# A change to a kernel

A Trainium2 kernel in raw Bass. Each change is traced through the code before it is run; then its result is given, and at the end why.

## The inputs

From the reference program:

~~~python
kernel_name = 'mk_conv_seq_d4_conv_nchw256_r2_3ae6a3'
~~~

The reference program's inputs, by name, type and shape:

~~~text
x: float32 [4, 128, 96, 96]
L0_conv_mag_w: float32 [128, 128]
L0_conv_mag_b: float32 [128]
L0_conv_phase_w: float32 [256, 256]
L0_conv_phase_b: float32 [256]
L0_conv_mag_gamma: float32 [128]
L0_conv_mag_beta: float32 [128]
L0_conv_mag_mean: float32 [128]
L0_conv_mag_var: float32 [128]
L0_conv_phase_gamma: float32 [256]
L0_conv_phase_beta: float32 [256]
L0_conv_phase_mean: float32 [256]
L0_conv_phase_var: float32 [256]
L0_conv_alpha: float32 [1]
L1_conv_cv1_w: float32 [64, 128]
L1_conv_cv1_b: float32 [64]
L1_conv_scale_w: float32 [1, 64, 1, 1]
L1_conv_in_proj_w: float32 [128, 64]
L1_conv_conv_w: float32 [64, 1, 3, 3]
L1_conv_conv_b: float32 [64]
L1_conv_x_proj_w: float32 [4, 10, 64]
L1_conv_dt_w: float32 [4, 64, 8]
L1_conv_dt_b: float32 [4, 64]
L1_conv_A_logs: float32 [256, 1]
L1_conv_Ds: float32 [256]
L1_conv_ln_g: float32 [64]
L1_conv_ln_b: float32 [64]
L1_conv_out_proj_w: float32 [64, 64]
L1_conv_cv2_w: float32 [128, 64]
L1_conv_cv2_b: float32 [128]
L2_conv_cpe1_w: float32 [128, 1, 3, 3]
L2_conv_cpe1_b: float32 [128]
L2_conv_n1_g: float32 [128]
L2_conv_n1_b: float32 [128]
L2_conv_inproj_w: float32 [128, 128]
L2_conv_inproj_b: float32 [128]
L2_conv_actproj_w: float32 [128, 128]
L2_conv_actproj_b: float32 [128]
L2_conv_dwc_w: float32 [128, 1, 3, 3]
L2_conv_dwc_b: float32 [128]
L2_conv_qk_w: float32 [128, 256]
L2_conv_qk_b: float32 [256]
L2_conv_lepe_w: float32 [128, 1, 3, 3]
L2_conv_lepe_b: float32 [128]
L2_conv_outproj_w: float32 [128, 128]
L2_conv_outproj_b: float32 [128]
L2_conv_cpe2_w: float32 [128, 1, 3, 3]
L2_conv_cpe2_b: float32 [128]
L2_conv_n2_g: float32 [128]
L2_conv_n2_b: float32 [128]
L2_conv_fc1_w: float32 [128, 512]
L2_conv_fc1_b: float32 [512]
L2_conv_fc2_w: float32 [512, 128]
L2_conv_fc2_b: float32 [128]
L3_conv_weight: float32 [128, 128, 3, 3]
~~~

## The kernel

This version passes the check below. Parts that the changes do not touch are left out, as marked.

~~~python
from contextlib import ExitStack
import numpy as np
import concourse.bass as bass
from concourse import mybir
F32 = mybir.dt.float32
BF16 = mybir.dt.bfloat16
ACT = mybir.ActivationFunctionType
ALU = mybir.AluOpType
ds = bass.ds
P = 128
CM = 64
ROWS = 8
HALF = ROWS // 2
BANK = 512
CREDIT = 3
# ... lines 16 to 18 left out
TAPS = [(0, 0), (0, -1), (0, 1), (-1, 0), (1, 0), (-1, -1), (-1, 1), (1, -1), (1, 1)]
TERM_TAPS = (1, 2)
VECTOR_TAPS = (3, 4, 5, 6)
CHAIN = 1 + len(TERM_TAPS) + len(VECTOR_TAPS)
# ... lines 23 to 30 left out
def pipelined(eng, count, stages):
    deepest = max(lag for lag, _ in stages)
    def step(t, parity, whole):
        for lag, stage in stages:
            if whole or 0 <= t - lag < count:
                stage(t - lag, (parity - lag) % 2)
    start = min(deepest + 1, count)
    pairs = (count - 1 - start) // 2
    for t in range(start):
        step(t, t % 2, False)
    if pairs >= 2:
        with eng.Fori(0, pairs, 1) as k:
            for u in range(2):
                step(2 * k + (start + u), (start + u) % 2, True)
        start += 2 * pairs
    for t in range(start, count + deepest):
        step(t, t % 2, False)
def build(nc, t, out):
    B, _, S, _ = t["x"].shape
    NB = S // ROWS
    N = S * S
    BLK = ROWS * S
    HC = HALF * S
    SP = S + 2
    NT = BLK // P
    REGION = max(SP * SP, 25 * BLK // 2)
# ... lines 57 to 63 stand in the diff
        return i * (NB * each) + (b * each + step)
    def landed(i, b, p):
        return i * (8 * NB) + (b * 8 + (16 - 8 * p))
    ctx = ExitStack()
    with ctx:
        def sb(name, shape, dt=F32):
            return ctx.enter_context(nc.sbuf_tensor(name, shape, dt))
        def sem(name):
            return ctx.enter_context(nc.semaphore(name))
# ... lines 73 to 78 stand in the diff
        def padded(k):
            return R[k][:, 0:SP * SP].rearrange("p (h w) -> p h w", w=SP)
        def flat(k, b):
            return R[k][:, ds(BLK * b, BLK)]
# ... lines 83 to 89 stand in the diff
            return R[k][:, n * BLK:(n + 1) * BLK]
        def halves(ap):
            return ap.rearrange("p (a c) -> p a c", a=2)
        def by_rows(ap):
            return ap.rearrange("p (a r w) -> p a r w", a=2, w=S)
        names = {}
        def mat(name, cols=P, rows=P, dt=F32):
            names[name] = sb("m_" + name, [rows, cols], dt)
            return names[name]
# ... lines 99 to 106 left out
        same_half = mat("same_half")
        dwl1 = mat("dwl1")
        w_dt = [mat(f"w_dt{n}") for n in range(2)]
        w_B = [mat(f"w_B{n}") for n in range(2)]
        w_C = [mat(f"w_C{n}") for n in range(2)]
# ... lines 112 to 121 stand in the diff
        kv, kv_rot, kmean = mat("kv"), mat("kv_rot"), mat("kmean")
# ... lines 123 to 132 stand in the diff
            at[name] = width
            width += groups[name] if name in groups else 1
        host_width = at[CHIP_COLS[0]]
        cols = sb("cols", [P, width])
        def col(name, n=0, rows=slice(0, P)):
            return cols[rows, at[name] + n:at[name] + n + 1]
        def tap_weight(conv, tap):
            return col("taps", 9 * convs.index(conv) + tap_column(tap))
# ... lines 141 to 152 stand in the diff
            block_signals.append((s, owner))
            return s
        setup_loaded = sem("setup_loaded")
        late_loaded = sem("late_loaded")
        setup_vec = sem("setup_vec")
        setup_act = sem("setup_act")
        setup_pe = sem("setup_pe")
        ready = sem("ready")
# ... lines 161 to 172 left out
        b_act = signal("b_act", "a")
        c_sets = []
# ... lines 175 to 186 left out
        d_norm = signal("d_norm", "v")
        d_gate = signal("d_gate", "g")
# ... lines 189 to 195 stand in the diff
        e2_conv = signal("e2_conv", "p")
        e2_sum = signal("e2_sum", "v")
# ... lines 198 to 220 left out
        f2_log = signal("f2_log", "a")
        f2_z = signal("f2_z", "a")
# ... lines 223 to 230 stand in the diff
        f2_out = signal("f2_out", "p")
# ... lines 232 to 238 stand in the diff
        g_fc2 = signal("g_fc2", "p")
        g_x3 = signal("g_x3", "v")
# ... lines 241 to 252 left out
        borders = sem("borders")
        term_done = {n: sem(f"term_done{n}") for n in TERM_TAPS}
        tap_done = [sem(f"tap_done{n}") for n in range(CHAIN)]
# ... lines 256 to 265 left out
        def all_done(eng, i, *signals):
            eng.wait_ge(ready, 1)
            for s in signals:
                k = 4 if s is g_fc1 or s is g_gelu else 1
                eng.wait_ge(s, i * (NB * k) + (NB + CREDIT) * k)
# ... lines 271 to 276 left out
        xp_r = R[1][0:RANK, 0:4 * P]
        dt_r = R[1][0:RANK, 512:512 + 4 * P]
        bc_r = R[1][0:2, 1024:1024 + 4 * P]
        half_ones = R[1][0:2, 1536:1664]
        ones_row = R[1][0:1, 1664:1792]
# ... lines 282 to 287 stand in the diff
        loads = [
            (ident[:, :], t["c_ident"]), (cen128[:, :], t["c_cen128"]), (avg128[:, :], t["c_avg128"]),
# ... lines 290 to 302 left out
        for conv in shifted:
            for q in range(4):
                c0 = at["taps"] + 9 * convs.index(conv) + 6 * (q % 2)
# ... lines 306 to 312 left out
        for sweep in range(2):
# ... lines 314 to 320 left out
        def by_row(ap):
            return ap.rearrange("p (r w) -> p r w", w=S)
        def is_first(b):
            return isinstance(b, int) and b == 0
        def following(b):
            return b if isinstance(b, int) and b == NB - 1 else b + 1
# ... lines 327 to 342 left out
        def shifted_rows(p):
            return work[:, 6 * BLK + p * REP:6 * BLK + (p + 1) * REP]
# ... lines 345 to 357 left out
        def sweep_block(sweep, b):
            return b if sweep == 0 else b * (-1) + (NB - 1)
        block = ctx.enter_context(nc.Block())
        @block.sync
        def _(sp):
# ... lines 363 to 369 left out
            sp.wait_ge(ready, 1)
            with sp.Fori(0, B, 1) as i:
                def load_x(b, p):
                    sp.wait_ge(l0_high, done(i, b - 2))
                    sp.dma_start(x_tile[p], t["x"][ds(i, 1), :, ds(ROWS * b, ROWS), :]
                                 .rearrange("a c h w -> (a c) (h w)")).then_inc(x_in[p], 16)
                def load_tok_table(b, p):
                    sp.wait_ge(f1_kc, done(i, b - 2))
# ... lines 378 to 395 stand in the diff
                    sp.dma_start(R[3][:, 2 * p * BLK:(2 * p + 2) * BLK],
                                 t["tab_ch"][ds(b, 1), :, :].rearrange("a p n -> (a p) n")).then_inc(f2_tab[p], 16)
                def store(b, p):
                    sp.wait_ge(h_scale, done(i, b))
                    sp.dma_start(out[ds(i, 1), :, ds(ROWS * b, ROWS), :].rearrange("a c h w -> (a c) (h w)"),
# ... lines 401 to 406 stand in the diff
                    load_shifted(b, b)
                all_done(sp, i, f1_kv)
                for b in range(2):
                    load_ch_table(b, b)
                pipelined(sp, NB - 2, [(0, lambda b, p: load_ch_table(b + 2, p)), (0, lambda b, p: load_shifted(b + 2, p))])
                pipelined(sp, NB, [(0, store)])
            for p in range(2):
                sp.wait_ge(h_store[p], 16 + B * NB // 2 * 16)
        @block.gpsimd
        def _(g):
            credit(g, "g")
            g.wait_ge(ready, 1)
            with g.Fori(0, B, 1) as i:
# ... lines 420 to 427 left out
                def first_sum(b, p):
# ... lines 429 to 431 left out
                    g.tensor_tensor(tile(4 + p), tile(p), tile(2 + p), ALU.add).then_inc(b_taps[0], 1)
                pipelined(g, NB, [(1, first_sum)])
                for sweep in range(2):
# ... lines 435 to 441 stand in the diff
                        y = flat(3, sweep_block(sweep, b))
                        g.wait_ge(c["hc"], done(i, b))
                        g.tensor_tensor(y, y, tile(4 + p), ALU.add).then_inc(c["y"], 1)
                    if sweep == 0:
# ... lines 446 to 448 left out
                def gate(b, p):
                    z = flat(1, b)[0:CM]
                    g.wait_ge(d_norm, done(i, b))
                    g.tensor_tensor(z, tile(2 + p)[0:CM], z, ALU.mult).then_inc(d_gate, 1)
# ... lines 453 to 470 stand in the diff
                    if isinstance(b, int) and b == 0:
                        g.tensor_copy(region_tile(3, 10), tile(p)).then_inc(f1_ksum, 1)
                    else:
                        g.wait_ge(f1_ksum, done(i, b - 1))
                        g.tensor_tensor(region_tile(3, 10), region_tile(3, 10), tile(p), ALU.add).then_inc(f1_ksum, 1)
# ... lines 476 to 486 left out
                taps = [add_term("cpe2", tap) for tap in TERM_TAPS]
# ... lines 488 to 492 left out
        def _(a):
# ... lines 494 to 503 left out
            with a.Fori(0, B, 1) as i:
# ... lines 505 to 513 left out
                def silu_z(b, p):
                    a.wait_ge(a_mm, done(i, b))
                    a.activation(pad_rows(3, b, slice(CM, P), up=1), rows_of(pair(3))[CM:P], ACT.Identity,
                                 bias=col("xc_b", rows=slice(CM, P)))
# ... lines 518 to 520 left out
                def silu_u(b, p):
# ... lines 522 to 524 left out
                    a.activation(turned.rearrange("p (a r) w -> p a r w", a=2), rows_of(pair(2 * p))[CM:P], ACT.Silu,
                                 bias=col("l1_cb", rows=slice(CM, P))).then_inc(b_act, 1)
# ... lines 527 to 535 left out
                for sweep in range(2):
                    c = c_sets[sweep]
                    def soft(b, p):
# ... lines 539 to 541 left out
                        if sweep == 1 and is_first(b):
                            a.wait_ge(c_sets[0]["du"], done(i, NB - 1))
# ... lines 544 to 552 stand in the diff
                        a.wait_ge(c["step"], done(i, b))
                        a.wait_ge(c["hc" if sweep == 0 else "y"], done(i, b - 2))
                        a.activation(tile(4 + p), tile(p), ACT.Exp, scale=col(f"l1_A{sweep}")).then_inc(c["decay"], 1)
# ... lines 556 to 561 left out
                def squares(b, p):
# ... lines 563 to 565 left out
                def root(b, p):
# ... lines 567 to 573 left out
                def first_tap(conv, k, tile_of, free):
                    def stage(b, p):
                        free(b)
                        a.activation(by_row(tile_of(p)), prow(k, b), ACT.Identity, scale=tap_weight(conv, TAPS[0]),
                                     bias=col(conv + "_b")).then_inc(tap_done[0], 1)
# ... lines 579 to 585 stand in the diff
                def term(conv, n, k, used):
                    def stage(b, p):
# ... lines 588 to 594 stand in the diff
                def squares(b, p):
                    a.wait_ge(e1["yc"], done(i, b))
                    a.wait_ge(e1["tn"], done(i, b - 2))
                    a.activation(halves(tile(2 + p)), pair(2 + 2 * p), ACT.Square).then_inc(e1["sq"], 1)
                def root(b, p):
                    a.wait_ge(e1["var"], done(i, b))
# ... lines 601 to 617 stand in the diff
                    a.activation(by_row(region_tile(3, p)), prow(0, b), ACT.Copy).then_inc(f1_stage, 1)
                def key_exp(b, p):
# ... lines 620 to 641 left out
                def lepe_centre(b, p):
                    a.wait_ge(f2_lepe, done(i, b - 2))
                    a.activation(by_row(tile(4 + p)), prow(0, b), ACT.Identity, scale=tap_weight("lepe", TAPS[0]),
                                 bias=col("lepe_b")).then_inc(f2_centre, 1)
# ... lines 646 to 657 left out
                    def stage(b, p):
                        a.wait_ge(g_fc1, steps(i, b, 4, 4 * CREDIT + j + 1))
                        a.activation(halves(tile(4 + j)), pair(0), ACT.Gelu, bias=col("fc1_o", j)).then_inc(g_gelu, 1)
# ... lines 661 to 675 left out
        def _(pe):
# ... lines 677 to 692 left out
            for j in range(4):
                last = pe.matmul(psum[:, 3, 4 + j:5 + j], raw_fc1[:, P * j:P * (j + 1)], col("n2_b"), start=True, stop=True)
            last.then_inc(setup_pe, 1)
            pe.wait_ge(ready, 1)
            def product(bank, terms):
                for s in range(2):
                    for n, (weights, moving) in enumerate(terms):
                        last = pe.matmul(psum[:, bank + s, 0:HC], weights[:, :], moving(s),
                                         start=(n == 0), stop=(n == len(terms) - 1))
                return last
            def flat_rows(k, b):
                return lambda s: R[k][:, ds(BLK * b + HC * s, HC)]
            def image_rows(k, b, dh=0, dw=0):
# ... lines 706 to 713 stand in the diff
                    pe.wait_ge(l0_relu, done(i, b - 1))
                    product(0, [(ph_a, lambda s: high[p][:, 1 + HALF * s:1 + HALF * (s + 1), :]),
# ... lines 716 to 718 left out
                def xz(b, p):
# ... lines 720 to 723 left out
                    product(5, [(w_z, image_rows(0, b))]).then_inc(a_mm, 1)
                pipelined(pe, NB, [(3, xz), (0, l0)])
                def l1_conv(b, p):
                    pe.wait_ge(b_act, done(i, b - 2))
                    pe.wait_ge(b_taps[3], done(i, b))
                    product(2 * p, [(dwl1, image_rows(3, b, *scan_tap(5))), (same_half, static(tile(6 + p)))])\
                        .then_inc(b_mm, 1)
                pipelined(pe, NB, [(3, l1_conv)])
# ... lines 732 to 749 stand in the diff
                    pe.wait_ge(d_turned, done(i, b))
                    product(2 * p, [(cen64, static(tile(4 + p)))]).then_inc(d_yc, 1)
                def var(b, p):
                    pe.wait_ge(d_sq, done(i, b))
                    pe.wait_ge(d_log, done(i, b - 1))
                    product(4, [(avg128, static(tile(p)))]).then_inc(d_var, 1)
                def l1_out(b, p):
                    pe.wait_ge(d_gate, done(i, b))
                    pe.wait_ge(d_out, done(i, b - 1))
                    product(6, [(w_l1out, flat_rows(1, b))]).then_inc(d_mm, 1)
# ... lines 760 to 767 stand in the diff
                    product(2 + 2 * p, [(cen128, image_rows(1, b))]).then_inc(e1["yc"], 1)
                def var(b, p):
                    pe.wait_ge(e1["sq"], done(i, b))
                    pe.wait_ge(e1["log"], done(i, b - 1))
                    product(6, [(avg128, static(tile(2 + p)))]).then_inc(e1["var"], 1)
                all_done(pe, i, d_norm)
                pipelined(pe, NB, [(3, centre), (4, var), (1, convolve)])
                def in_act(b, p):
                    pe.wait_ge(e2_ti, done(i, b - 1))
                    pe.wait_ge(e2_act, done(i, b - 1))
# ... lines 778 to 788 stand in the diff
                    pe.wait_ge(f1_bias, done(i, b - 2))
                    pe.wait_ge(f1_vT, done(i, b - 2))
                    for n in range(NT):
                        tokens = region_tile(3, p)[:, P * n:P * (n + 1)]
                        pe.matmul(kin[:, n, 0:P], tokens, w_k[:, :], start=True, stop=True)
                        last = pe.transpose(kin[:, n, P:2 * P], tokens, ident[:, :])
                    last.then_inc(f1_mm, 1)
                def kv_sum(b, p):
# ... lines 797 to 799 left out
                    for n in range(NT):
                        first = isinstance(b, int) and b == 0 and n == 0
                        final = isinstance(b, int) and b == NB - 1 and n == NT - 1
                        last = pe.matmul(psum[:, 6, 0:2 * P], tile(4 + p)[:, P * n:P * (n + 1)], kcs(p)[:, n, :],
# ... lines 804 to 807 left out
                acc = region_tile(3, 8)
# ... lines 809 to 813 left out
                for n in range(NT):
                    last = pe.matmul(psum[:, 6, 300:301], region_tile(3, 10)[:, P * n:P * (n + 1)], col("one"),
# ... lines 816 to 830 left out
                def attend(b, p):
# ... lines 832 to 834 left out
                    for s in range(2):
                        pe.matmul(psum[:, 4 + s, 0:HC], kv[:, :], static(region_tile(3, 4 + p))(s), start=True, stop=False)
                        last = pe.matmul(psum[:, 4 + s, 0:HC], kv_rot[:, :], static(region_tile(3, 6 + p))(s), start=False,
                                         stop=False)
# ... lines 839 to 853 stand in the diff
                    product(6, [(w_out, static(tile(2 + p)))]).then_inc(f2_out, 1)
                pipelined(pe, NB, [(0, query), (1, denominator), (2, attend), (3, project), (2, convolve)])
                def g_centre(b, p):
                    pe.wait_ge(g_t, done(i, b))
                    pe.wait_ge(g_tn, done(i, b - 1))
                    product(2, [(cen128, flat_rows(3, b))]).then_inc(g_yc, 1)
# ... lines 860 to 863 left out
                def up(j):
                    def stage(b, p):
                        if j == 0:
                            pe.wait_ge(g_tn, done(i, b))
                        pe.wait_ge(g_gelu, steps(i, b, 4, 4 * CREDIT + j))
                        product(0, [(fc1[:, P * j:P * (j + 1)], flat_rows(2, b))]).then_inc(g_fc1, 1)
                    return stage
                def down(j):
                    def stage(b, p):
                        if j == 0:
                            pe.wait_ge(g_x3, done(i, b - 1))
                        pe.wait_ge(g_gelu, steps(i, b, 4, 4 * CREDIT + j + 1))
                        for s in range(2):
                            last = pe.matmul(psum[:, 4 + s, 0:HC], fc2[:, P * j:P * (j + 1)], static(tile(4 + j))(s),
                                             start=(j == 0), stop=(j == 3))
                        if j == 3:
                            last.then_inc(g_fc2, 1)
# ... lines 881 to 896 left out
        def _(v):
# ... lines 898 to 967 left out
            with v.Fori(0, B, 1) as i:
# ... lines 969 to 1008 left out
                def scan_tap_stage(n):
                    def stage(b, p):
                        sofar = by_row(tile(4 + p))
                        v.wait_ge(b_taps[n - 2], done(i, b))
                        if n == 4:
                            v.wait_ge(b_mm, done(i, b - 2))
                        v.scalar_tensor_tensor(out=by_row(tile(6 + p)) if n == 4 else sofar,
                                               in0=prow(3, b, *scan_tap(n)), scalar=col("l1taps", n), in1=sofar,
                                               op0=ALU.mult, op1=ALU.add).then_inc(b_taps[n - 1], 1)
                    return stage
                pipelined(v, NB, [(2, scan_tap_stage(n)) for n in (2, 3, 4)])
                for sweep in range(2):
                    c = c_sets[sweep]
                    edge = BLK - 1 if sweep == 0 else 0
# ... lines 1023 to 1040 stand in the diff
                        v.wait_ge(c["C"], done(i, b))
                        y = flat(3, b) if sweep == 0 else tile(4 + p)
                        v.tensor_tensor(halves(y), halves(tile(6 + p)), pair(6), ALU.mult).then_inc(c["hc"], 1)
                    pipelined(v, NB, [(3, input_term), (3, scan), (3, outputs), (1, step_size)])
                def rows(b, p):
                    v.wait_ge(d_yc, done(i, b - 2))
                    v.scalar_tensor_tensor(out=tile(4 + p)[0:CM], in0=flat(2, b)[0:CM], scalar=col("Dsum", rows=slice(0, CM)),
                                           in1=flat(3, b)[0:CM], op0=ALU.mult, op1=ALU.add).then_inc(d_rows, 1)
                def normalise(b, p):
# ... lines 1050 to 1052 left out
                def residual(b, p):
                    v.wait_ge(d_mm, done(i, b))
                    for s in range(2):
                        x = prow(0, b, rows=HALF, skip=HALF * s)
                        last = v.scalar_tensor_tensor(out=x, in0=pair(6)[:, s].rearrange("p (r w) -> p r w", w=S),
                                                      scalar=col("cv2_b"), in1=x, op0=ALU.add, op1=ALU.add)
                    last.then_inc(d_out, 1)
# ... lines 1060 to 1087 stand in the diff
                    v.wait_ge(f1_ksum, done(i, b - 2))
                    v.wait_ge(f1_ks, done(i, b - 2))
                    v.tensor_tensor(by_tile(tile(p)), token_psum(p)[:, :, 0:P],
                                    kbias[:, :].unsqueeze(1).broadcast_to((P, NT, P)), ALU.add).then_inc(f1_bias, 1)
# ... lines 1092 to 1108 left out
                v.tensor_copy(region_tile(3, 8)[:, 0:2 * P], psum[:, 6, 0:2 * P]).then_inc(kv_vec, 1)
                v.wait_ge(kv_pe, i * 3 + 1)
                v.tensor_copy(region_tile(3, 9)[:, 0:2 * P], psum[:, 7, 0:2 * P])
                v.tensor_scalar(kmean[:, :], headmask[:, :], psum[:, 6, 300:301], 1.0 / N, ALU.mult, ALU.mult)\
                    .then_inc(kv_vec, 1)
                v.wait_ge(kv_pe, i * 3 + 2)
                v.scalar_tensor_tensor(out=kv[:, :], in0=psum[:, 0, 0:P], scalar=1.0 / N, in1=headmask[:, :],
# ... lines 1116 to 1130 stand in the diff
                def query_phi(b, p):
                    v.wait_ge(f2_exp, done(i, b))
                    v.wait_ge(f2_qs, done(i, b - 2))
                    v.scalar_tensor_tensor(out=halves(tile(p)), in0=pair(0), scalar=col("q_b1"),
                                           in1=halves(region_tile(3, 8 + p)), op0=ALU.add, op1=ALU.max).then_inc(f2_phi, 1)
                def weigh(b, p):
                    v.wait_ge(f2_z, done(i, b))
                    v.tensor_tensor(halves(tile(p)), halves(tile(p)), pair(2), ALU.mult).then_inc(f2_phiz, 1)
                def residual2(b, p):
                    v.wait_ge(f2_out, done(i, b))
                    for s in range(2):
                        x = prow(1, b, rows=HALF, skip=HALF * s)
# ... lines 1143 to 1153 stand in the diff
                    v.wait_ge(g_tap7, done(i, b))
                    v.scalar_tensor_tensor(out=by_row(flat(3, b)), in0=prow(1, b, *TAPS[8]),
                                           scalar=tap_weight("cpe2", TAPS[8]), in1=by_row(chain_tile("cpe2", 2, p)),
                                           op0=ALU.mult, op1=ALU.add).then_inc(g_t, 1)
                def g_normalise(b, p):
                    v.wait_ge(g_rstd, done(i, b))
                    v.tensor_tensor(halves(flat(2, b)), halves(tile(2 + p)), pair(2), ALU.mult).then_inc(g_tn, 1)
# ... lines 1161 to 1164 left out
                taps = [chain_tap(v, i, "cpe2", tap, 1, lambda p: chain_tile("cpe2", 2, p)) for tap in VECTOR_TAPS]
                pipelined(v, NB, [(1, taps[0]), (1, taps[1]), (5, x3), (1, taps[2]), (1, taps[3]), (1, tap_7), (1, tap_8),
                                  (3, g_normalise)])
def constants(S):
# ... lines 1169 to 1176 left out
    half = np.zeros((2, P), f)
# ... lines 1178 to 1241 left out
~~~

## The check

Each version is built for the chip and then run in the instruction-level simulator with its race detector on. The run must end, and the outputs must be finite and agree with the reference within bounds. A version can fail by a data race, a semaphore race, a deadlock, NaN or inf, wrong values, a read of memory that it has not written, or a refusal by the build. The simulator fills memory that was never written with NaN and refuses most reads of bytes that still belong to an earlier tile.

## Change 1, to the kernel above

~~~diff
--- before.py
+++ after.py
@@ -57,7 +57,7 @@
     QUARTER = BLK // 4
     GROUP = HALF * SP
     REP = 4 * GROUP
-    scratch = nc.dram_tensor("scratch", [P, SP * SP], F32).ap()
+    scratch = {c: nc.dram_tensor("scratch_" + c, [P, SP * SP], F32).ap() for c in ("cpe1", "dwc", "lepe")}
     def done(i, b):
         return i * NB + (b + (1 + CREDIT))
     def steps(i, b, each, step):
@@ -73,6 +73,7 @@
         psum = ctx.enter_context(nc.psum_tensor("psum", [P, 8, BANK], F32))
         def pair(bank):
             return psum[:, bank:bank + 2, 0:HC]
+        bu_flat = psum[:, 4:6, :].rearrange("p a c -> p (a c)")[:, 0:BLK]
         def rows_of(ap):
             return ap.rearrange("p a (r w) -> p a r w", w=S)
         R = [sb(f"region{k}", [P, REGION]) for k in range(4)]
@@ -83,7 +84,6 @@
         def prow(k, b, dh=0, dw=0, rows=ROWS, skip=0):
             return padded(k)[:, ds(ROWS * b + (1 + dh + skip), rows), 1 + dw:1 + dw + S]
         work = sb("work", [P, 6 * BLK + 2 * REP])
-        relu_tiles = work[:, 8 * BLK:10 * BLK]
         def tile(n):
             return work[:, n * BLK:(n + 1) * BLK]
         def region_tile(k, n):
@@ -112,10 +112,8 @@
         cen64 = mat("cen64")
         w_l1out = mat("w_l1out")
         convs = ("cpe1", "dwc", "lepe", "cpe2")
-        diag = {c: [mat(f"{c}_{n}") for n in range(9 - CHAIN)] for c in convs if c != "lepe"}
-        shift_mask = mat("shift_mask", 32)
-        reptaps = {"lepe": mat("lepe_reptaps", 12)}
-        shifted = {"lepe": mat("lepe_shifted", 3 * P)}
+        diag = {c: [mat(f"{c}_{n}") for n in range(9 - CHAIN)] for c in convs if c == "cpe2"}
+        shifted = {c: mat(c + "_shifted", 3 * P) for c in convs[:3]}
         w_in, w_act, w_q, w_out = mat("w_in"), mat("w_act"), mat("w_q"), mat("w_out")
         w_k = mat("w_k")
         kbias = mat("kbias")
@@ -123,10 +121,12 @@
         fc1 = mat("fc1", 4 * P)
         fc2 = mat("fc2", 4 * P)
         w3 = mat("w3", 9 * P, dt=BF16)
-        def tapped(i, conv, b):
-            return i * (3 * NB) + (b + (("cpe1", "dwc", "cpe2").index(conv) * NB + 1 + CREDIT))
-        def termed(i, conv, b):
-            return i * (3 * NB) + (b + (("cpe1", "dwc", "cpe2").index(conv) * NB + 1))
+        def tapped(i, b):
+            return i * NB + (b + (1 + CREDIT))
+        def sided(i, conv, b, taps):
+            return i * (6 * NB) + (b * 2 + (convs.index(conv) * 2 * NB + taps))
+        def termed(i, b):
+            return i * NB + (b + 1)
         groups = {"fc1_b": 4, "taps": 36, "l1taps": 6, "l1_D": 4, "fc1_o": 4}
         at, width = {}, 0
         for name in HOST_COLS + CHIP_COLS:
@@ -141,12 +141,12 @@
         def chain_tap(eng, i, conv, n, k, tile_of):
             def stage(b, p):
                 tgt = by_row(tile_of(p))
-                eng.wait_ge(tap_done[n - 1], tapped(i, conv, b))
+                eng.wait_ge(tap_done[n - 1], tapped(i, b))
                 eng.scalar_tensor_tensor(out=tgt, in0=prow(k, b, *TAPS[n]), scalar=tap_weight(conv, TAPS[n]), in1=tgt,
                                          op0=ALU.mult, op1=ALU.add).then_inc(tap_done[n], 1)
             return stage
         def chain_tile(conv, n, p):
-            return region_tile(0, 2 * n + p) if conv == "cpe2" else tile((0, 4, 6)[n] + p)
+            return region_tile(0, 2 * n + p)
         block_signals = []
         def signal(name, owner):
             s = sem(name)
@@ -189,7 +189,8 @@
         d_mm = signal("d_mm", "p")
         d_out = signal("d_out", "v")
         e1 = {k: signal(f"e1_{k}", o) for k, o in (
-            ("conv", "p"), ("t", "v"), ("yc", "p"), ("sq", "a"), ("var", "p"), ("log", "a"), ("rstd", "a"), ("tn", "v"))}
+            ("centre", "a"), ("conv", "p"), ("t", "v"), ("yc", "p"), ("sq", "a"), ("var", "p"), ("log", "a"), ("rstd", "a"), ("tn", "v"))}
+        e2_centre = signal("e2_centre", "a")
         e2_mm = signal("e2_mm", "p")
         e2_ti = signal("e2_ti", "v")
         e2_act = signal("e2_act", "a")
@@ -223,8 +224,6 @@
         f2_num = signal("f2_num", "p")
         f2_phiz = signal("f2_phiz", "v")
         f2_centre = signal("f2_centre", "a")
-        f2_left = signal("f2_left", "v")
-        f2_right = signal("f2_right", "v")
         f2_conv = signal("f2_conv", "p")
         f2_lepe = signal("f2_lepe", "v")
         f2_ta = signal("f2_ta", "g")
@@ -232,7 +231,13 @@
         f2_t2 = signal("f2_t2", "v")
         f2_tab = [sem(f"f2_tab{n}") for n in range(2)]
         v_stored = sem("v_stored")
-        f2_shift_begun = sem("f2_shift_begun")
+        x_stored = [sem(f"x_stored{n}") for n in range(2)]
+        x_shifted = [sem(f"x_shifted{n}") for n in range(2)]
+        ti_stored = [sem(f"ti_stored{n}") for n in range(2)]
+        ti_shifted = [sem(f"ti_shifted{n}") for n in range(2)]
+        shift_begun = sem("shift_begun")
+        rows_seen = sem("rows_seen")
+        side_taps = sem("side_taps")
         v_shifted = [sem(f"v_shifted{n}") for n in range(2)]
         g_fc1 = signal("g_fc1", "p")
         g_gelu = signal("g_gelu", "a")
@@ -282,6 +287,8 @@
         kb_row = R[1][0:1, 1792:1920]
         w3_nat = R[2][:, 0:9 * P]
         w3_T = R[2][:, 9 * P:18 * P]
+        reptaps = {c: R[3][:, 12 * n:12 * n + 12] for n, c in enumerate(shifted)}
+        shift_mask = R[3][:, 64:96]
         raw_in = R[3][:, 128:256]
         raw_act = R[3][:, 256:384]
         raw_fc1 = R[3][:, 384:896]
@@ -378,18 +385,52 @@
                     sp.wait_ge(f1_ks, done(i, b - 2))
                     sp.dma_start(region_tile(3, 6 + p), t["tab_tok"][ds(b, 1), :, :].rearrange("a p n -> (a p) n"))\
                         .then_inc(f1_tab[p], 16)
+                def stored_rows(b):
+                    return ds(ROWS * SP * b, (ROWS + 2 if isinstance(b, int) and b == NB - 1 else ROWS) * SP)
+                def fetch_shifted(conv, b, p, landed_sem):
+                    for q in range(4):
+                        rows = scratch[conv][:, ds(ROWS * SP * b + 2 * SP * q, GROUP)]
+                        sp.dma_start(shifted_rows(p)[32 * q:32 * q + 32, :].rearrange("c (j x) -> c j x", j=4),
+                                     rows.rearrange("(j c) x -> c j x", j=4)).then_inc(landed_sem, 16)
+                def rows_landed(stored, b, p):
+                    if is_first(b):
+                        sp.wait_ge(stored[p], landed(i, b, p))
+                        sp.sem_inc(rows_seen, 1)
+                    if not (isinstance(b, int) and b == NB - 1):
+                        sp.wait_ge(stored[1 - p], landed(i, b + 1, 1 - p))
+                        sp.sem_inc(rows_seen, 1)
+                def store_x(b, p):
+                    sp.wait_ge(d_out, done(i, b))
+                    sp.dma_start(scratch["cpe1"][:, stored_rows(b)], R[0][:, stored_rows(b)]).then_inc(x_stored[p], 16)
+                def load_x_shifted(b, p):
+                    rows_landed(x_stored, b, p)
+                    sp.wait_ge(e1["conv"], done(i, b - 2))
+                    fetch_shifted("cpe1", b, p, x_shifted[p])
+                def store_ti(b, p):
+                    if is_first(b):
+                        sp.wait_ge(borders, i * 5 + 3)
+                        sp.sem_inc(rows_seen, 1)
+                    sp.wait_ge(e2_ti, done(i, b))
+                    sp.dma_start(scratch["dwc"][:, stored_rows(b)], R[3][:, stored_rows(b)]).then_inc(ti_stored[p], 16)
+                def load_ti_shifted(b, p):
+                    rows_landed(ti_stored, b, p)
+                    if is_first(b):
+                        sp.wait_ge(e1["conv"], done(i, NB - 1))
+                        sp.sem_inc(rows_seen, 1)
+                    sp.wait_ge(e2_conv, done(i, b - 2))
+                    fetch_shifted("dwc", b, p, ti_shifted[p])
                 def store_v(b, p):
-                    rows = ds(ROWS * SP * b, (ROWS + 2 if isinstance(b, int) and b == NB - 1 else ROWS) * SP)
                     sp.wait_ge(e2_v, done(i, b))
-                    sp.dma_start(scratch[:, rows], R[0][:, rows]).then_inc(v_stored, 16)
+                    sp.dma_start(scratch["lepe"][:, stored_rows(b)], R[0][:, stored_rows(b)]).then_inc(v_stored, 16)
                 def load_shifted(b, p):
+                    if is_first(b):
+                        sp.wait_ge(e2_conv, done(i, NB - 1))
+                        sp.sem_inc(rows_seen, 1)
                     sp.wait_ge(f2_conv, done(i, b - 2))
                     if is_first(b):
+                        sp.sem_inc(rows_seen, 1)
                         sp.wait_ge(v_stored, i * (16 * NB) + 16 * NB)
-                    for q in range(4):
-                        rows = scratch[:, ds(ROWS * SP * b + 2 * SP * q, GROUP)]
-                        sp.dma_start(shifted_rows(p)[32 * q:32 * q + 32, :].rearrange("c (j x) -> c j x", j=4),
-                                     rows.rearrange("(j c) x -> c j x", j=4)).then_inc(v_shifted[p], 16)
+                    fetch_shifted("lepe", b, p, v_shifted[p])
                 def load_ch_table(b, p):
                     sp.wait_ge(f2_qc, done(i, b - 2))
                     sp.wait_ge(f2_qs, done(i, b - 2))
@@ -401,6 +442,8 @@
                                  tile(p)).then_inc(h_store[p], 16)
                 all_done(sp, i - 1, *G_ALL)
                 pipelined(sp, NB, [(0, load_x)])
+                pipelined(sp, NB, [(2, load_x_shifted), (0, store_x)])
+                pipelined(sp, NB, [(2, load_ti_shifted), (0, store_ti)])
                 pipelined(sp, NB, [(0, store_v)])
                 pipelined(sp, NB, [(0, load_tok_table)])
                 for b in range(2):
@@ -435,7 +478,7 @@
                     c = c_sets[sweep]
                     def du(b, p):
                         g.wait_ge(c["step"], done(i, b))
-                        g.wait_ge(c["h"], done(i, b - 2))
+                        g.wait_ge(c["bu"], done(i, b - 2))
                         g.tensor_tensor(tile(2 + p), tile(p), flat(2, sweep_block(sweep, b)), ALU.mult)\
                             .then_inc(c["du"], 1)
                     def add_y(b, p):
@@ -453,18 +496,14 @@
                 pipelined(g, NB, [(0, gate)])
                 def add_term(conv, n):
                     def stage(b, p):
-                        g.wait_ge(term_done[n], termed(i, conv, b))
-                        g.wait_ge(tap_done[n - 1], tapped(i, conv, b))
+                        g.wait_ge(term_done[n], termed(i, b))
+                        g.wait_ge(tap_done[n - 1], tapped(i, b))
                         g.tensor_tensor(chain_tile(conv, n, p), chain_tile(conv, n - 1, p), chain_tile(conv, n, p),
                                         ALU.add).then_inc(tap_done[n], 1)
                     return stage
-                taps = [add_term("cpe1", tap) for tap in TERM_TAPS]
-                pipelined(g, NB, [(0, tap) for tap in taps])
                 all_done(g, i, d_mm)
                 clear_frame(padded(3))
                 clear_frame(padded(1))
-                taps = [add_term("dwc", tap) for tap in TERM_TAPS]
-                pipelined(g, NB, [(3, tap) for tap in taps])
                 def ksum(b, p):
                     g.wait_ge(ready, 1)
                     g.wait_ge(f1_k, done(i, b))
@@ -544,9 +583,7 @@
                         a.activation(halves(tile(p)), pair(2 * p), ACT.Abs, bias=col(f"l1_dtb{sweep}")).then_inc(c["abs"], 1)
                         a.wait_ge(c["abs"], done(i, b))
                         a.activation(tile(p), tile(p), ACT.Exp, scale=-1.0).then_inc(c["exp"], 1)
-                        a.wait_ge(c["step"], done(i, b - 2))
-                        a.activation(halves(relu_tiles[:, BLK * p:BLK * (p + 1)]), pair(2 * p), ACT.Relu,
-                                     bias=col(f"l1_dtb{sweep}")).then_inc(c["relu"], 1)
+                        a.activation(pair(2 * p), pair(2 * p), ACT.Relu, bias=col(f"l1_dtb{sweep}")).then_inc(c["relu"], 1)
                         a.wait_ge(c["exp"], done(i, b))
                         a.activation(tile(p), tile(p), ACT.Ln, bias=col("one")).then_inc(c["log"], 1)
                     def decay(b, p):
@@ -579,7 +616,7 @@
                     return stage
                 def terms(conv, k, lag, rows, used):
                     def free(b):
-                        a.wait_ge(tap_done[1], tapped(i, conv, b - 2))
+                        a.wait_ge(tap_done[1], tapped(i, b - 2))
                         a.wait_ge(rows, done(i, following(b)))
                     return [(lag, first_tap(conv, k, lambda p: chain_tile(conv, 0, p), free))] +\
                         [(lag, term(conv, n, k, used)) for n in TERM_TAPS]
@@ -588,7 +625,7 @@
                         if n == TERM_TAPS[-1]:
                             a.wait_ge(used, done(i, b - 2))
                         else:
-                            a.wait_ge(tap_done[n + 1], tapped(i, conv, b - 2))
+                            a.wait_ge(tap_done[n + 1], tapped(i, b - 2))
                         a.activation(by_row(chain_tile(conv, n, p)), prow(k, b, *TAPS[n]), ACT.Copy,
                                      scale=tap_weight(conv, TAPS[n])).then_inc(term_done[n], 1)
                     return stage
@@ -601,17 +638,27 @@
                     a.activation(halves(tile(2 + p)), pair(6), ACT.Ln, bias=col("eps")).then_inc(e1["log"], 1)
                     a.wait_ge(e1["log"], done(i, b))
                     a.activation(tile(2 + p), tile(2 + p), ACT.Exp, scale=-0.5).then_inc(e1["rstd"], 1)
+                def cpe1_centre(b, p):
+                    a.wait_ge(d_out, done(i, b))
+                    a.wait_ge(e1["t"], done(i, b - 2))
+                    a.activation(by_row(tile(p)), prow(0, b), ACT.Identity, scale=tap_weight("cpe1", TAPS[0]),
+                                 bias=col("cpe1_b")).then_inc(e1["centre"], 1)
                 all_done(a, i, d_gate)
                 a.preload_act_table_set("natural_log_exp_and_others")
-                pipelined(a, NB, terms("cpe1", 0, 0, d_out, e1["t"]) + [(3, squares), (4, root)])
+                pipelined(a, NB, [(0, cpe1_centre), (3, squares), (4, root)])
                 def silu_act(b, p):
                     a.wait_ge(e2_mm, done(i, b))
                     a.activation(halves(flat(2, b)), pair(2), ACT.Silu, bias=col("act_o")).then_inc(e2_act, 1)
                 def silu_v(b, p):
                     a.wait_ge(e2_sum, done(i, b))
                     a.activation(prow(0, b), by_row(tile(2 + p)), ACT.Silu).then_inc(e2_v, 1)
+                def dwc_centre(b, p):
+                    a.wait_ge(e2_ti, done(i, b))
+                    a.wait_ge(e2_sum, done(i, b - 2))
+                    a.activation(by_row(tile(p)), prow(3, b), ACT.Identity, scale=tap_weight("dwc", TAPS[0]),
+                                 bias=col("dwc_b")).then_inc(e2_centre, 1)
                 a.wait_ge(borders, i * 5 + 3)
-                pipelined(a, NB, terms("dwc", 3, 3, e2_ti, e2_sum) + [(5, silu_v), (0, silu_act)])
+                pipelined(a, NB, [(0, silu_act), (5, dwc_centre), (7, silu_v)])
                 def stage(b, p):
                     a.wait_ge(e2_v, done(i, b))
                     a.wait_ge(f1_mm, done(i, b - 2))
@@ -706,8 +753,15 @@
                 return lambda s: prow(k, b, dh, dw, rows=HALF, skip=HALF * s)
             def static(ap):
                 return lambda s: ap[:, HC * s:HC * (s + 1)]
-            def taps(conv, k, b):
-                return [(d, image_rows(k, b, *tap)) for d, tap in zip(diag[conv], TAPS[CHAIN:])]
+            def shifted_taps(conv, bank, p, fresh):
+                rows = shifted_rows(p).rearrange("p (j r w) -> p j r w", j=4, w=SP)
+                for dw in range(3):
+                    for j in range(4):
+                        for s in range(2):
+                            c0, half = P * dw + 32 * j, slice(CM * s, CM * s + CM)
+                            last = pe.matmul(psum[32 * j:32 * j + 32, bank + s, 0:HC], shifted[conv][half, c0:c0 + 32],
+                                             rows[half, j, :, dw:dw + S], start=(fresh and dw == 0), stop=(dw == 2))
+                return last
             with pe.Fori(0, B, 1) as i:
                 def l0(b, p):
                     pe.wait_ge(l0_high, done(i, b))
@@ -732,18 +786,21 @@
                 for sweep in range(2):
                     c = c_sets[sweep]
                     def dt(b, p):
-                        pe.wait_ge(c["relu"], done(i, b - 2))
+                        pe.wait_ge(c["step"], done(i, b - 2))
                         product(2 * p, [(w_dt[sweep], flat_rows(2, sweep_block(sweep, b)))]).then_inc(c["dt"], 1)
                     def bc(b, p):
                         if sweep == 1 and is_first(b):
-                            pe.wait_ge(c_sets[0]["bu"], done(i, NB - 1))
+                            pe.wait_ge(c_sets[0]["h"], done(i, NB - 1))
                             pe.wait_ge(c_sets[0]["hc"], done(i, NB - 1))
-                        pe.wait_ge(c["bu"], done(i, b - 1))
-                        product(4, [(w_B[sweep], flat_rows(2, sweep_block(sweep, b)))]).then_inc(c["B"], 1)
+                        pe.wait_ge(c["h"], done(i, b - 1))
+                        whole = flat(2, sweep_block(sweep, b))
+                        pe.matmul(bu_flat[:, 0:BANK], w_B[sweep][:, :], whole[:, 0:BANK], start=True, stop=True)
+                        pe.matmul(bu_flat[:, BANK:BLK], w_B[sweep][:, :], whole[:, BANK:BLK], start=True, stop=True)\
+                            .then_inc(c["B"], 1)
                         pe.wait_ge(c["hc"], done(i, b - 1))
                         product(6, [(w_C[sweep], flat_rows(2, sweep_block(sweep, b)))]).then_inc(c["C"], 1)
-                    all_done(pe, i, b_act if sweep == 0 else c_sets[0]["relu"])
-                    pipelined(pe, NB, [(0, dt), (3, bc)])
+                    all_done(pe, i, b_act if sweep == 0 else c_sets[0]["step"])
+                    pipelined(pe, NB, [(3, bc), (0, dt)])
                 def yc(b, p):
                     pe.wait_ge(d_norm, done(i, b - 2))
                     pe.wait_ge(d_rows, done(i, b))
@@ -760,8 +817,9 @@
                 pipelined(pe, NB, [(4, l1_out), (2, var), (1, yc)])
                 def convolve(b, p):
                     pe.wait_ge(e1["t"], done(i, b - 1))
-                    pe.wait_ge(d_out, done(i, following(b)))
-                    product(0, taps("cpe1", 0, b)).then_inc(e1["conv"], 1)
+                    pe.wait_ge(x_shifted[p], i * (32 * NB) + (b * 32 + (64 - 32 * p)))
+                    pe.sem_inc(shift_begun, 1)
+                    shifted_taps("cpe1", 0, p, True).then_inc(e1["conv"], 1)
                 def centre(b, p):
                     pe.wait_ge(e1["t"], done(i, b))
                     pe.wait_ge(e1["tn"], done(i, b - 2))
@@ -778,11 +836,12 @@
                     product(0, [(w_in, flat_rows(2, b))])
                     product(2, [(w_act, flat_rows(2, b))]).then_inc(e2_mm, 1)
                 def dwc(b, p):
-                    pe.wait_ge(e2_ti, done(i, following(b)))
+                    pe.wait_ge(ti_shifted[p], i * (32 * NB) + (b * 32 + (64 - 32 * p)))
                     pe.wait_ge(e2_sum, done(i, b - 2))
-                    product(4 + 2 * p, taps("dwc", 3, b)).then_inc(e2_conv, 1)
+                    pe.sem_inc(shift_begun, 1)
+                    shifted_taps("dwc", 4 + 2 * p, p, True).then_inc(e2_conv, 1)
                 all_done(pe, i, e1["tn"])
-                pipelined(pe, NB, [(4, dwc), (0, in_act)])
+                pipelined(pe, NB, [(0, in_act), (6, dwc)])
                 def keys(b, p):
                     kin = token_psum(p)
                     pe.wait_ge(f1_stage, done(i, b))
@@ -839,15 +898,8 @@
                     last.then_inc(f2_num, 1)
                 def convolve(b, p):
                     pe.wait_ge(v_shifted[p], i * (32 * NB) + (b * 32 + (64 - 32 * p)))
-                    pe.sem_inc(f2_shift_begun, 1)
-                    rows = shifted_rows(p).rearrange("p (j r w) -> p j r w", j=4, w=SP)
-                    for dw in range(3):
-                        for j in range(4):
-                            for s in range(2):
-                                c0, half = P * dw + 32 * j, slice(CM * s, CM * s + CM)
-                                last = pe.matmul(psum[32 * j:32 * j + 32, 4 + s, 0:HC], shifted["lepe"][half, c0:c0 + 32],
-                                                 rows[half, j, :, dw:dw + S], start=False, stop=(dw == 2))
-                    last.then_inc(f2_conv, 1)
+                    pe.sem_inc(shift_begun, 1)
+                    shifted_taps("lepe", 4, p, False).then_inc(f2_conv, 1)
                 def project(b, p):
                     pe.wait_ge(f2_ta, done(i, b))
                     pe.wait_ge(f2_t2, done(i, b - 1))
@@ -1023,18 +1075,18 @@
                     def step_size(b, p):
                         v.wait_ge(c["log"], done(i, b))
                         v.wait_ge(c["relu"], done(i, b))
-                        v.tensor_tensor(tile(p), tile(p), relu_tiles[:, BLK * p:BLK * (p + 1)], ALU.add).then_inc(c["step"], 1)
+                        v.tensor_tensor(halves(tile(p)), halves(tile(p)), pair(2 * p), ALU.add).then_inc(c["step"], 1)
                     def input_term(b, p):
                         v.wait_ge(c["du"], done(i, b))
                         v.wait_ge(c["B"], done(i, b))
-                        v.tensor_tensor(halves(tile(2 + p)), halves(tile(2 + p)), pair(4), ALU.mult).then_inc(c["bu"], 1)
+                        v.tensor_tensor(bu_flat, tile(2 + p), bu_flat, ALU.mult).then_inc(c["bu"], 1)
                     def scan(b, p):
                         v.wait_ge(c["bu"], done(i, b))
                         v.wait_ge(c["decay"], done(i, b))
                         first = isinstance(b, int) and b == 0
                         start = col("zero") if first else tile(7 - p)[:, edge:edge + 1]
                         way = (lambda ap: ap) if sweep == 0 else (lambda ap: ap[:, ::-1])
-                        v.tensor_tensor_scan(way(tile(6 + p)), way(tile(4 + p)), way(tile(2 + p)), initial=start,
+                        v.tensor_tensor_scan(way(tile(6 + p)), way(tile(4 + p)), way(bu_flat), initial=start,
                                              op0=ALU.mult, op1=ALU.add).then_inc(c["h"], 1)
                     def outputs(b, p):
                         v.wait_ge(c["h"], done(i, b))
@@ -1060,28 +1112,40 @@
                 all_done(v, i, c_sets[1]["y"])
                 pipelined(v, NB, [(5, residual), (3, normalise), (0, rows)])
                 def add_taps(b, p):
-                    v.wait_ge(tap_done[-1], tapped(i, "cpe1", b))
+                    v.wait_ge(side_taps, sided(i, "cpe1", b, 2))
                     v.wait_ge(e1["conv"], done(i, b))
-                    v.tensor_tensor(prow(1, b).rearrange("p (a r) w -> p a r w", a=2), by_rows(chain_tile("cpe1", 2, p)),
+                    v.tensor_tensor(prow(1, b).rearrange("p (a r) w -> p a r w", a=2), by_rows(tile(p)),
                                     rows_of(pair(0)), ALU.add).then_inc(e1["t"], 1)
                 def normalise(b, p):
                     v.wait_ge(e1["rstd"], done(i, b))
                     v.tensor_tensor(halves(flat(2, b)), halves(tile(2 + p)), pair(2 + 2 * p), ALU.mult)\
                         .then_inc(e1["tn"], 1)
-                taps = [chain_tap(v, i, "cpe1", tap, 0, lambda p: chain_tile("cpe1", 2, p)) for tap in VECTOR_TAPS]
-                pipelined(v, NB, [(5, normalise), (2, add_taps)] + [(1, tap) for tap in taps])
+                def side_tap(conv, k, acc, n, centre):
+                    def stage(b, p):
+                        if n == 1:
+                            v.wait_ge(centre, done(i, b))
+                        else:
+                            v.wait_ge(side_taps, sided(i, conv, b, 1))
+                        v.scalar_tensor_tensor(out=by_row(tile(acc + p)), in0=prow(k, b, *TAPS[n]),
+                                               scalar=tap_weight(conv, TAPS[n]), in1=by_row(tile(acc + p)),
+                                               op0=ALU.mult, op1=ALU.add).then_inc(side_taps, 1)
+                    return stage
+                left = side_tap("cpe1", 0, 0, 1, e1["centre"])
+                right = side_tap("cpe1", 0, 0, 2, e1["centre"])
+                pipelined(v, NB, [(5, normalise), (2, add_taps), (1, left), (1, right)])
                 def ti(b, p):
                     v.wait_ge(e2_mm, done(i, b))
                     v.tensor_scalar(prow(3, b).rearrange("p (a r) w -> p a r w", a=2), rows_of(pair(0)), col("in_o"),
                                     None, ALU.add).then_inc(e2_ti, 1)
                 def add_taps(b, p):
-                    v.wait_ge(tap_done[-1], tapped(i, "dwc", b))
+                    v.wait_ge(side_taps, sided(i, "dwc", b, 2))
                     v.wait_ge(e2_conv, done(i, b))
                     v.wait_ge(e2_v, done(i, b - 2))
-                    v.tensor_tensor(halves(tile(2 + p)), halves(chain_tile("dwc", 2, p)), pair(4 + 2 * p), ALU.add)\
+                    v.tensor_tensor(halves(tile(2 + p)), halves(tile(p)), pair(4 + 2 * p), ALU.add)\
                         .then_inc(e2_sum, 1)
-                taps = [chain_tap(v, i, "dwc", tap, 3, lambda p: chain_tile("dwc", 2, p)) for tap in VECTOR_TAPS]
-                pipelined(v, NB, [(1, ti), (4, taps[0]), (5, add_taps), (4, taps[1]), (4, taps[2]), (4, taps[3])])
+                left = side_tap("dwc", 3, 0, 1, e2_centre)
+                right = side_tap("dwc", 3, 0, 2, e2_centre)
+                pipelined(v, NB, [(6, left), (6, right), (0, ti), (6, add_taps)])
                 def key_in(b, p):
                     v.wait_ge(f1_mm, done(i, b))
                     v.wait_ge(f1_kc, done(i, b - 2))
@@ -1116,15 +1180,8 @@
                                        op0=ALU.mult, op1=ALU.mult).then_inc(kv_vec, 1)
                 v.wait_ge(kv_pe, i * 3 + 3)
                 v.tensor_copy(kv_rot[:, :], psum[:, 1, 0:P]).then_inc(kv_vec, 1)
-                def lepe_side(n, before, after):
-                    def stage(b, p):
-                        acc = by_row(tile(4 + p))
-                        v.wait_ge(before, done(i, b))
-                        v.scalar_tensor_tensor(out=acc, in0=prow(0, b, *TAPS[n]), scalar=tap_weight("lepe", TAPS[n]),
-                                               in1=acc, op0=ALU.mult, op1=ALU.add).then_inc(after, 1)
-                    return stage
                 def add_taps(b, p):
-                    v.wait_ge(f2_right, done(i, b))
+                    v.wait_ge(side_taps, sided(i, "lepe", b, 2))
                     v.wait_ge(f2_conv, done(i, b))
                     v.wait_ge(f2_out, done(i, b - 2))
                     v.tensor_tensor(halves(tile(2 + p)), halves(tile(4 + p)), pair(4), ALU.add).then_inc(f2_lepe, 1)
@@ -1143,11 +1200,12 @@
                         last = v.scalar_tensor_tensor(out=x, in0=pair(6)[:, s].rearrange("p (r w) -> p r w", w=S),
                                                       scalar=col("out_b"), in1=x, op0=ALU.add, op1=ALU.add)
                     last.then_inc(f2_t2, 1)
-                left, right = lepe_side(1, f2_centre, f2_left), lepe_side(2, f2_left, f2_right)
+                left = side_tap("lepe", 0, 4, 1, f2_centre)
+                right = side_tap("lepe", 0, 4, 2, f2_centre)
                 pipelined(v, NB, [(2, left), (2, right), (0, query_phi), (1, weigh), (3, residual2), (2, add_taps)])
                 def tap_7(b, p):
                     acc = by_row(chain_tile("cpe2", 2, p))
-                    v.wait_ge(tap_done[-1], tapped(i, "cpe2", b))
+                    v.wait_ge(tap_done[-1], tapped(i, b))
                     v.scalar_tensor_tensor(out=acc, in0=prow(1, b, *TAPS[7]), scalar=tap_weight("cpe2", TAPS[7]), in1=acc,
                                            op0=ALU.mult, op1=ALU.add).then_inc(g_tap7, 1)
                 def tap_8(b, p):
~~~

### Trace

1. Hunks in order.
 - `scratch` becomes three DRAM tensors.
 - `bu_flat` is a view of PSUM banks 4 and 5. `relu_tiles` goes.
 - `diag` stays for cpe2 only, and `shifted` is built for cpe1, dwc and lepe. `reptaps` and `shift_mask` move into R[3] columns 0:36 and 64:96.
 - `tapped` and `termed` now count cpe2 only. `sided` counts `side_taps`.
 - New semaphores: `centre`, `e2_centre`, `x_stored`, `x_shifted`, `ti_stored`, `ti_shifted`, `rows_seen`, `side_taps`; `shift_begun` replaces `f2_shift_begun`.
 - Sync engine: store and shifted reload for cpe1 and dwc.
 - Pool: `du` waits `bu`; the cpe1 and dwc adds go.
 - Activation: Relu in place in PSUM; centre taps only.
 - Tensor: `shifted_taps`, new B matmuls, new waits and stage orders.
 - Vector: step, input and scan operands move to PSUM; side taps.

2. Shapes. R[0..3] hold `SP * SP`, and `bu_flat[:, BANK:BLK]` must not be empty, so S > 64. S = 128 would need four regions of 67,600 B, above the partition. S is 96, from `x: float32 [4, 128, 96, 96]`: BLK 768, HC 384, NB 12, SP 98. The first B matmul writes 512 columns (bank 4), the second 256 columns (bank 5). Neither crosses a bank, and each has its own start. The flattening of two full adjacent banks is contiguous.

3. Space. Mats removed: 4 × 128 for `diag`, plus 32 and 12. Added: 2 × 128 × 3 = 768. The net is +212 floats = 848 B per partition. The total depends on the mats at lines 99 to 106, which are left out, so it cannot be formed. It may be tight at S = 96: regions 153,664 B and work 30,976 B already make 184,640 B. This stays a small risk.

4. Is the scan phase ordered in banks 0..3? `dt(b)` waits `step(b-2)`. Abs reads `pair(2p)`; Relu follows the wait on `abs` and writes the same fp32 words. `step_size` waits `log` and `relu` and has one SBUF and one PSUM input, which is legal. The removed wait on `step(b-2)` is covered, because the Relu of b follows `dt(b)`, which followed `step(b-2)`. Sweep 1 waits for all of `c_sets[0]["step"]`. Closed.

5. Banks 4 and 5. `bc(b)` waits `h(b-1)`, the last reader of `bu_flat`. `input_term` waits `B` and `du`, then writes in place. The scan waits `bu` and takes one SBUF tensor and one PSUM tensor; the Trainium skill's PSUM page allows one PSUM tensor input, so the limit is kept. All accesses are fp32. `du(b)` rewrites `tile(2+p)` after `bu(b-2)`, now its last reader. `decay` rewrites `tile(4+p)` after `hc` or `y` of b-2, which follow `h`. Bank 4 is next written by `var` in phase D, downstream of `d_rows`, which Vector issues after the scans and all of `y`. Closed.

6. Scan deadlock? Tensor step t runs `bc(t-3)`, then `dt(t)`. `bc(t-3)` needs `h` and `hc` of t-4, from Vector step t-1. That Vector step also needs `log(t-2)`, whose `dt(t-2)` was issued at Tensor step t-2. `dt(t)` needs `step(t-2)`, also from Vector step t-1. No cycle.

7. Stores to scratch. `stored_rows(b)` covers padded rows 8b..8b+7, with 10 rows for the last block. `d_out(b)` covers rows up to 8b+8, so every stored row is final. A fetch with q = 3 reads rows 8b+6..8b+9, which need store b+1. `rows_landed` waits `stored[1-p]` for b+1 and, at b = 0, also its own. Values: b=0 waits x_stored[0] ≥ 16 and x_stored[1] ≥ 16; b=1 waits x_stored[0] ≥ 32; b=10 waits x_stored[1] for block 11; b=11 waits nothing and its 10 stored rows have already landed.

8. Can two DMAs in flight confuse one semaphore? `load_x_shifted` is listed first with lag 2. At step t it waits for store t-1. Store t-3, of the same parity, was waited for at step t-2, and store t+1 is not yet issued. So each count is met by one store only. `x_shifted[p]` gets 4 × 16 = 64 per block: the waits are 64, 64, 128, and the next fetch of that parity waits `conv(b-2)`, after Tensor consumed the count. Per image this is 32·NB. The dwc pairs count the same.

9. Work overlap. `shifted_rows(0)` starts at 6·BLK and covers tiles 6 and 7. Their scan readers end before `hc`, `y`, `d_rows` and then `d_out`, which reaches the first fetch. In E1 and E2 the chain tiles 4..7 are no longer used. The dwc fetch at b=0 waits `e1["conv"]` for NB-1, and the lepe fetch waits `e2_conv` for NB-1. Whether the left-out phase D lines touch tiles 6 and 7 is not visible; the printed ones use 0..5.

10. Borders. `store_ti` waits `borders ≥ i*5+3`, the count Activation already uses before E2. R[0]'s frame reaches the sync engine only if it was cleared before `d_gate`; that clear is in left-out lines, but the old cpe1 taps reached the frame through the same `d_gate` and `d_out` chain. Who overwrites R[0] and R[3] later? `silu_v` on R[0] and `f1_stage` on R[3] lie downstream of the shifted fetches, issued after every store had been waited for.

11. `shifted_taps`. Partitions 32q+c hold rows from 2q. Half s=0 takes q 0 and 1 (dh -1 and +1), and s=1 takes q 2 and 3. Three dw values give six taps; centre and two side taps complete nine. The bias comes once, in the centre. With `fresh`, the first matmul on each quadrant j and bank s has start at dw=0, and each bank × quadrant holds one group. The Trainium skill's PSUM page says start clears bank × quadrants written, so no group clears another. The two row tiles write different banks. lepe keeps start False over the attend matmuls.

12. `side_taps`. Per image 6·NB = 3 convs × 2·NB. For cpe1 b=0: left raises it to 1, right waits 1, and add waits 2. dwc starts at 2·NB, lepe at 4·NB. In every pipeline left and right share a lag, so increments alternate. One engine increments it, and each tap's read of the accumulator waits for the one before. `tapped` drops to NB per image, matching cpe2 alone.

13. E1 and E2 cycles? E1: `conv(b)` needs the fetch, which needs `d_out(b+1)`; Vector has issued all of D by then. `add_taps(t-2)` at Vector step t needs Tensor step t-1, which needs Vector work of step t-1 at latest. E2: Tensor step t runs `in_act(t)`, then `dwc(t-6)`, which needs `e2_ti(t-5)` and `e2_sum(t-8)`. Vector `left(t-6)` needs the centre from Activation step t-1, which needs `e2_sum(t-8)` from Vector step t-2. `add_taps(t-6)` needs `e2_v(t-8)`, Activation step t-1. No cycle.

14. Setup. `reptaps` and `shift_mask` now share R[3] with staging from column 128; the ranges 0:36 and 64:96 are disjoint from it. The loads iterate over `shifted`; the builder of the matrices is left out, so its generality cannot be confirmed.

15. Weighing. No fault was found in printed lines. The riskiest new access is the scratch fetch two rows into block b+1, closed by `sp.wait_ge(stored[1 - p], landed(i, b + 1, 1 - p))`. What remains is SBUF space and the unseen setup lines. The forecast is a pass.

Verdict before the run: it passes the check (chance of passing: 80 in 100).

### Result

The version passed the check. It also gave the right result on a Trainium2 chip.

## Why change 1 passed

A near version failed with a semaphore race:

~~~text
SemaphoreRace: SP (I-217) waits for semaphore $213 x_stored0 >= 16, which can be met by SP (I-198) (incremented it to 16) and also by SP (I-206) (incremented it to 32): on hardware the wait may pass after either.
~~~

From that version to this one (the hunks that bear on the fault; 2 others are left out):

~~~diff
--- before.py
+++ after.py
@@ -392,24 +393,30 @@
                         sp.dma_start(shifted_rows(p)[32 * q:32 * q + 32, :].rearrange("c (j x) -> c j x", j=4),
                                      rows.rearrange("(j c) x -> c j x", j=4)).then_inc(landed_sem, 16)
+                def rows_landed(stored, b, p):
+                    if is_first(b):
+                        sp.wait_ge(stored[p], landed(i, b, p))
+                        sp.sem_inc(rows_seen, 1)
+                    if not (isinstance(b, int) and b == NB - 1):
+                        sp.wait_ge(stored[1 - p], landed(i, b + 1, 1 - p))
+                        sp.sem_inc(rows_seen, 1)
                 def store_x(b, p):
                     sp.wait_ge(d_out, done(i, b))
                     sp.dma_start(scratch["cpe1"][:, stored_rows(b)], R[0][:, stored_rows(b)]).then_inc(x_stored[p], 16)
                 def load_x_shifted(b, p):
+                    rows_landed(x_stored, b, p)
                     sp.wait_ge(e1["conv"], done(i, b - 2))
-                    sp.wait_ge(x_stored[p], landed(i, b, p))
-                    if following(b) is not b:
-                        sp.wait_ge(x_stored[1 - p], landed(i, b + 1, 1 - p))
                     fetch_shifted("cpe1", b, p, x_shifted[p])
                 def store_ti(b, p):
                     if is_first(b):
                         sp.wait_ge(borders, i * 5 + 3)
+                        sp.sem_inc(rows_seen, 1)
                     sp.wait_ge(e2_ti, done(i, b))
                     sp.dma_start(scratch["dwc"][:, stored_rows(b)], R[3][:, stored_rows(b)]).then_inc(ti_stored[p], 16)
                 def load_ti_shifted(b, p):
-                    sp.wait_ge(e1["conv"], done(i, NB - 1))
+                    rows_landed(ti_stored, b, p)
+                    if is_first(b):
+                        sp.wait_ge(e1["conv"], done(i, NB - 1))
+                        sp.sem_inc(rows_seen, 1)
                     sp.wait_ge(e2_conv, done(i, b - 2))
-                    sp.wait_ge(ti_stored[p], landed(i, b, p))
-                    if following(b) is not b:
-                        sp.wait_ge(ti_stored[1 - p], landed(i, b + 1, 1 - p))
                     fetch_shifted("dwc", b, p, ti_shifted[p])
                 def store_v(b, p):
@@ -433,6 +443,6 @@
                 all_done(sp, i - 1, *G_ALL)
                 pipelined(sp, NB, [(0, load_x)])
-                pipelined(sp, NB, [(0, store_x), (3, load_x_shifted)])
-                pipelined(sp, NB, [(0, store_ti), (2, load_ti_shifted)])
+                pipelined(sp, NB, [(2, load_x_shifted), (0, store_x)])
+                pipelined(sp, NB, [(2, load_ti_shifted), (0, store_ti)])
                 pipelined(sp, NB, [(0, store_v)])
                 pipelined(sp, NB, [(0, load_tok_table)])
~~~

The easiest place to break is SP's two-parity count of stores to scratch. `x_stored[0]` rises by 16 at stores 0, 2, 4 and so on. Fetch 0 needs `x_stored[0]` at `landed(i, 0, 0)`, which is 16 in the first image.

In the near version `(0, store_x), (3, load_x_shifted)` issues store 2 at step 2, before fetch 0 waits at step 3. Nothing makes SP wait for store 0 first. The message names that pair: I-217 waits for 16, which I-198 (to 16) or I-206 (to 32) can meet. These are stores 0 and 2 of the first image, since only `store_x` at parity 0 raises `x_stored[0]`, by 16 each time.

Here `pipelined(sp, NB, [(2, load_x_shifted), (0, store_x)])` runs fetch 0's wait at step 2 before store 2 is issued. Later, fetch b waits for store b+1, while store b+3 comes after it in program order. The `ti` pair had the same hazard with `(0, store_ti), (2, load_ti_shifted)`; the swapped order removes it. Its failure was not run.

The message shows the rule: a wait must not be open to an uncounted increment that can stand in for one it counts and that is ordered neither after the wait nor after the increments it counts. The Trainium skill's DMA page gives the hardware reason: two DMAs in flight on one semaphore can fill the count before the earlier one has landed. `rows_seen` and the dropped repeat waits also differ; no run separates them from the reordering.

The trace in hindsight. The forecast was right. Step 8 decided it: "`load_x_shifted` is listed first with lag 2", so no two stores of one parity are in flight at a wait. It speaks only of the wait for store t-1. The b = 0 wait on its own parity, the one the near message names, gets only the count of 16 in step 7; the same order closes it, since store 2 follows in step 2. Step 13 leaves out SP's own stream in its cycle check. One detail of step 8 is false at t = 3: store 0 was not "waited for at step t-2" but at step 2, by that b = 0 wait. The conclusion stands. Space (step 3), the R[0] border clear (step 10), tiles 6 and 7 in phase D (step 9) and the matrix builder (step 14) rested on left-out lines. The pass shows that the build found space and that the checked run met no fault there.

To carry over. When DMAs of alternating blocks share one semaphore per parity, list the issues and waits of the issuing engine step by step, the first block's own wait included, and check that each second DMA on that semaphore, where the wait for the first does not count it, is issued after that wait, or is otherwise ordered after the first's increment.
